# Softmax attention, normalisation, linear-attention layers and a gated mixture of experts

A Trainium2 kernel in raw Bass, and a series of changes to it. Each change is traced through the code, then its result is given.

The attention part walks 16 blocks of eight key tiles, 128 units in all, in 64 runs of two units. TensorE writes score tiles, row maxima and weighted values into PSUM banks; ScalarE walks the list `ST_JOBS` in order, waiting for `st_full` before each job and raising `st_done` after it, and writes the exponentials into the eight-slot `probs` ring. VectorE reduces the maxima of later blocks, GpSimd splits them into two parts and normalises finished blocks, and the sync engine moves the maximum rows. `values` accumulates a block in `PV_BANK` and raises `pv_done` once per unit; `copy_output` moves the block to `o_sb` and raises `o_copied`, which the next block's first `values` waits for. From `FIRST_WIDE`, where no maximum is left to compute, a unit's two scores share one exponential; projection, normalisation, the linear-attention layers and the experts follow.

## The inputs

The reference program's inputs, by name, type and shape:

~~~text
x: float32 [2, 64, 32, 32]
L0_conv_Wq: float32 [64, 64]
L0_conv_bq: float32 [64]
L0_conv_Wk: float32 [64, 64]
L0_conv_bk: float32 [64]
L0_conv_Wv: float32 [64, 64]
L0_conv_bv: float32 [64]
L0_conv_Wo: float32 [64, 64]
L0_conv_bo: float32 [64]
L0_conv_gn_w: float32 [64]
L0_conv_gn_b: float32 [64]
L1_attn_v_matrix: float32 [4, 8, 1, 64, 64]
L1_attn_q_matrix: float32 [4, 8, 1, 64, 64]
L1_ffn_router_w: float32 [64, 8]
L1_ffn_router_b: float32 [8]
L1_ffn_expert_w: float32 [8, 64, 64]
L1_ffn_expert_b: float32 [8, 64]
~~~

## The kernel

This version passes the check below. Parts that the changes do not touch are left out, as marked.

~~~python
from contextlib import ExitStack
from concourse import mybir
ALU = mybir.AluOpType
ACT = mybir.ActivationFunctionType
AX_X = mybir.AxisListType.X
AX_XY = mybir.AxisListType.XY
AX_XYZ = mybir.AxisListType.XYZ
F32 = mybir.dt.float32
F32R = mybir.dt.float32r
BF16 = mybir.dt.bfloat16
U32 = mybir.dt.uint32
P = 128
B = 2
C = 64
N = 1024
H = 8
DH = C // H
NH = 512
HALVES = N // NH
TT = N // P
QB = 256
QT = QB // P
PP = H // 2
BLOCKS = [(b, pp, qh) for b in range(B) for pp in range(PP) for qh in range(HALVES)]
UNITS = TT * len(BLOCKS)
HT = NH // P
VW = 32
LAYERS = 4
NHEAD = 8
E = 8
SCALE = float(DH) ** -0.5
EPS = 1e-5
PARTS = 3
HG = 4
MAX_ROW = 96
SPLIT = 2
OPERAND_LOADS = 10
COMBOS = SPLIT * SPLIT
HEAD_AT = 64
TOP_ROW = COMBOS * DH
HALF_ROWS = 64
SCORE_ROWS = TOP_ROW + SPLIT
CHUNKS = (("q", 0), ("k", 0), ("k", 1), ("q", 1))
BY_POOL_CHUNK = 3
WARM_COLS = 256
SMALL_BANK = 3
TOGETHER = 2
RUNS = UNITS // TOGETHER
RUNS_OF = TT // TOGETHER
PAIRS_OF = 2 * TOGETHER
PHASE = 3
VALUES_LAG = 4
LEAD = TT + 2
CATCH_UP = (0, 1)
FILL_FROM = 7
FILL = 8
DIRECT = 2
NORM_LAG = 3
NORM_AFTER = 5
LAST = len(BLOCKS) - 1
ATTN_T_BANKS = (2, 0, 2)
ST_BANKS = (4, 5, 6)
WIDE_BANKS = (0, 2, 4)
WIDE_SMALL = 6
PV_BANK = 7
P_RING = 8
IN_REST = 11
PROJ_BANKS = (1, 3)
CEN_BANKS = (0, 2, 4, 5)
QUARTER = N // P // 4
LN1_ORDER = (2, 3, 0, 1)
PIECES = ((0, 4), (4, 6), (6, 8))
YT_BANKS = (6, 7, 0, 1)
GT_BANKS = (2, 5)
GB_BANKS = (3, 4, 0, 1, 5)
MOE_BANKS = (6, 7)
OUT_PIECES = ((0, NH), (NH, NH + QB), (NH + QB, N))
GB_LAG = 4
MOE = [(c, b, k) for c in range(2) for k in range(E // 2) for b in range(B)]
BY_POOL = [i for i in range(len(MOE)) if i % 3 == 1]
BY_DVE = [i for i in range(len(MOE)) if i not in BY_POOL]
SCALED = 6
def conv_attn_hybrid_kernel(nc, x, wqk, sel, wv, wo, cols, bv_row, vt, q_pairs, router, expw, expb, rb_row, consts, cbf, ones, out):
    with ExitStack() as ctx:
        def sb(name, shape, dt=F32):
            return ctx.enter_context(nc.sbuf_tensor(name, shape, dt))
        def sem(name):
            return ctx.enter_context(nc.semaphore(name))
        parts_dram = nc.dram_tensor("parts_scratch", (B, SPLIT, P, N), F32, kind="Internal").ap()
        psum = ctx.enter_context(nc.psum_tensor("psum", [P, 8, 512], F32))
# ... lines 91 to 183 left out
            "m_full w_ready u_full u_ready tt_full tt_ready gram_full gram_ready attn2_full t2_ready cen2_full sq2_ready "
            "y_ready yt_full yt_ready logits_read delta_ready exp2_ready gate_zeroed gate_split gt_full "
            "gt0_ready var_ready root_ready rstd_ready gt1_ready gb_full gb_copied scaled_dve scaled_pool moe_done out_done expb_split").split()
        S = {n: sem(n) for n in names}
        ops_in = [sem(f"ops_in{slot}") for slot in range(B * PP)]
        mrow_in = [sem(f"mrow_in{i}") for i in range(2)]
        parts_out = [sem(f"parts_out{b}") for b in range(B)]
        def max_jobs(g):
            start = LEAD + TOGETHER * (g + sum(e < g for e in CATCH_UP))
            return [v for v in range(start, start + TOGETHER * (1 + (g in CATCH_UP))) if v < UNITS]
        def max_of(v):
            blk, k = divmod(v, TT)
            return blk, k // 2, 1 - k % 2
        def scores_of(g):
            a, b = TOGETHER * g, TOGETHER * g + 1
            return [(a, 0), (b, 0), (a, 1), (b, 1)] if max_jobs(g) else [(a, 0), (a, 1), (b, 0), (b, 1)]
        def ends_phase(p):
            return p % PHASE == PHASE - 1
        def phase_end_from(p):
            return p + (PHASE - 1 - p) % PHASE
        FIRST_WIDE = min(g for g in range(RUNS) if not max_jobs(g))
        WIDE_PAIR = PAIRS_OF * FIRST_WIDE
        values_goal, block_done = {}, {}
        goal = 0
        for p in range(PAIRS_OF * RUNS):
            wide = p >= WIDE_PAIR
            if p % PAIRS_OF == PAIRS_OF - 1 if wide else ends_phase(p):
                block_end = 2 * TT * (goal // (2 * TT) + 1)
                goal = max(0, min(block_end, 2 * TOGETHER * (p // PAIRS_OF) if wide else p - VALUES_LAG))
                values_goal[p] = goal
                if goal == block_end:
                    block_done[goal // (2 * TT) - 1] = p
        def rows_pair(blk):
            p = PAIRS_OF * (RUNS_OF * blk - 3) + PAIRS_OF - 1
            return p if p >= WIDE_PAIR else phase_end_from(p)
        def output_pair(blk):
            p = block_done[blk]
            return p + 2 * (PAIRS_OF if p >= WIDE_PAIR else PHASE)
        def small_jobs(p):
            jobs = []
            if p == phase_end_from(PAIRS_OF * (RUNS_OF - 1) - 1):
                jobs.append(("max_r", 1, 0))
            jobs += [("out_t", blk, 0) for blk in block_done if blk < LAST and output_pair(blk) == p]
            jobs += [("max_t", blk, 0) for blk in range(DIRECT, LAST + 1) if rows_pair(blk) == p]
            return jobs
        ST_JOBS = [("max_r", 0, 0)]
        for g in range(RUNS):
            for i in range(PAIRS_OF):
                p = PAIRS_OF * g + i
                if g < FIRST_WIDE:
                    ST_JOBS.append(("scores", *scores_of(g)[i]))
                elif i % 2:
                    ST_JOBS.append(("unit", p // 2, 0))
                if g >= FIRST_WIDE and i < PAIRS_OF - 1:
                    continue
                for e in range(PAIRS_OF * g, p + 1) if g >= FIRST_WIDE else (p,):
                    ST_JOBS += small_jobs(e)
            if g == 0:
                ST_JOBS += [("qk", hf, 0) for hf in range(HALVES)]
        st_index = {job: q for q, job in enumerate(ST_JOBS)}
        first_wide = min(n for kind, n, _ in ST_JOBS if kind == "unit")
        wide_at = st_index["unit", first_wide, 0]
        def st_banks(q):
            kind, n, _ = ST_JOBS[q]
            if kind == "unit":
                bank = WIDE_BANKS[(n - first_wide) % len(WIDE_BANKS)]
                return (bank, bank + 1)
            return (WIDE_SMALL if q > wide_at else ST_BANKS[q % len(ST_BANKS)],)
        def st_before(q):
            return max((p for p in range(q) if set(st_banks(p)) & set(st_banks(q))), default=-1)
        copies_behind = {}
        for blk in range(LAST):
            g, i = divmod(block_done[blk], PAIRS_OF)
            job = ("scores", *scores_of(g)[i]) if g < FIRST_WIDE else ("unit", TOGETHER * g + 1, 0)
            copies_behind[st_index[job]] = blk
        def exp_of(u, h):
            return st_index["unit", u, 0] if u >= first_wide else st_index["scores", u, h]
        block = ctx.enter_context(nc.Block())
        @block.sync
        def _(sp):
            sp.dma_start(x_sb[:, 0:NH], x[:, 0:NH]).then_inc(S["in_x0"], 16)
            sp.dma_start(wqk_sb[:, 0, :], wqk[:, 0, :]).then_inc(S["in_w"], 16)
            sp.dma_start(consts_sb[:, 0, :], consts[:, 0:P]).then_inc(S["in_eye"], 16)
            sp.dma_start(cols_sb[:], cols).then_inc(S["in_cols"], 16)
            sp.dma_start(x_sb[:, NH:], x[:, NH:]).then_inc(S["in_x1"], 16)
            sp.dma_start(wv_sb[:], wv).then_inc(S["in_v"], 16)
            sp.dma_start(bv_sb[:], bv_row).then_inc(S["in_bv"], 16)
            sp.dma_start(wqk_sb[:, 1, :], wqk[:, 1, :]).then_inc(S["in_wqk1"], 16)
            def ones_rows(b):
                sp.wait_ge(S["fill_ready"], 1)
                sp.wait_ge(S["padded"], 2 * (b + 1))
                slots = slice(1, PP) if b == 0 else slice(PP, B * PP)
                for i in range(2):
                    at = HEAD_AT * i + TOP_ROW
                    sp.dma_start(kop[at:at + SPLIT, slots, :].rearrange("p a (c n) -> p (a c) n", n=NH).bitcast(F32),
                                 fill[:, 0:1, :].broadcast_to([SPLIT, HALVES * (slots.stop - slots.start), NH])
                                 ).then_inc(S["in_fill"], 16)
            def store_parts(b):
                sp.wait_ge(S[f"parts{b}"], HALVES)
                for s in range(SPLIT):
                    sp.dma_start(parts_dram[b, s, :, :], part[s][:, b, :]).then_inc(parts_out[b], 16)
            def operands(slot):
                b, pp = divmod(slot, PP)
                sp.wait_ge(parts_out[b], 16 * SPLIT)
                rows = parts_dram[b].rearrange("s (d v) n -> (s d) v n", d=DH)
# ... lines 289 to 296 left out
            def max_rows(i):
                b, pp, qh = BLOCKS[i]
                sp.wait_ge(S["st_done"], st_index["max_t", i, 0] + 1)
                for h in range(2):
                    at = HEAD_AT * h + TOP_ROW
                    sp.dma_start(qop[at:at + SPLIT, b * PP + pp, qh * NH:(qh + 1) * NH].bitcast(F32),
                                 max_row[h * SPLIT * HT:(h + 1) * SPLIT * HT, i % 2, :]).then_inc(mrow_in[i % 2], 16)
# ... lines 304 to 338 left out
        def _(pe):
# ... lines 340 to 343 left out
            def rep_constants():
                pe.wait_ge(S["eye_rep_ready"], 4)
                pe.wait_ge(S["in_cols"], 16)
                for w in range(2):
                    last = nc.tensor.matmul(psum[:, SMALL_BANK, w:w + 1], eye_rep[:, w, :], cols_sb[:, 0:1],
                                            start=True, stop=True, skip_group_check=True)
                last.then_inc(S["small_full"], 1)
# ... lines 351 to 357 left out
            def queries_and_keys(b, hf, bank):
                return nc.tensor.matmul(psum[:, bank, :], wqk_sb[:, b, :], x_sb[:, hf * NH:(hf + 1) * NH],
                                        start=True, stop=True)
            def v_tiles(first):
                c = first // 4
                for t in range(first, first + 2):
                    last = nc.tensor.matmul(psum[:, 6 + c, (t % 4) * P:(t % 4 + 1) * P], x_sb[:, t * P:(t + 1) * P],
                                            wv_sb[:], start=True, stop=True, skip_group_check=True)
                if first % 4 == 2:
                    last.then_inc(S["v_full"], 1)
            def max_half(v, c):
                blk, t, h = max_of(v)
                b, pp, qh = BLOCKS[blk]
                at = slice(HEAD_AT * h, HEAD_AT * h + HALF_ROWS)
                if c == 0:
                    if v >= 2:
                        pe.wait_ge(S["slot_free"], v - 1)
                    if v == 0:
                        pe.wait_ge(S["rep_cols_ready"], 2)
                        pe.wait_ge(S["rep_dve"], 2)
                    if v == TT:
                        pe.wait_ge(S["rep_pool"], 1)
                    if v % (HALVES * TT) == 0 and blk:
                        pe.wait_ge(S["in_fill"], 32 * (b + 1))
                        pe.wait_ge(ops_in[b * PP + pp], 16 * OPERAND_LOADS)
                elif v == 0:
                    pe.wait_ge(S["rep_dve"], 3)
                last = nc.tensor.matmul(psum[:, 2 * (v % 2) + c, :],
                                        qop[at, b * PP + pp, qh * NH + t * P:qh * NH + (t + 1) * P],
                                        kop[at, b * PP + pp, c * NH:(c + 1) * NH], start=True, stop=True)
                if c == HALVES - 1:
                    last.then_inc(S["slot_full"], 1)
            def st_free(job):
                q = st_index[job]
                if st_before(q) >= 0:
                    pe.wait_ge(S["st_done"], st_before(q) + 1)
                return st_banks(q)[0]
            def scores(u, h):
                blk, mt = divmod(u, TT)
                b, pp, qh = BLOCKS[blk]
                if mt == 0:
                    if blk < DIRECT and h == 0:
                        pe.wait_ge(S["first_row_in"], blk + 1)
                    elif blk < DIRECT:
                        pe.wait_ge(S["st_done"], st_index["max_r", blk, 0] + 1)
                    else:
                        pe.wait_ge(mrow_in[blk % 2], 32 * ((blk - DIRECT) // 2 + 1))
                if u == 0 and h == 0:
                    pe.wait_ge(S["v_out"], 1)
                if u < first_wide:
                    bank = st_free(("scores", u, h))
                elif h == 0:
                    bank = st_free(("unit", u, 0))
                    if bank < 4:
                        pe.wait_ge(S["slot_free"], UNITS - (1 - bank // 2))
                else:
                    bank = st_banks(st_index["unit", u, 0])[1]
                at = slice(HEAD_AT * h, HEAD_AT * h + HALF_ROWS)
                last = nc.tensor.matmul(psum[:, bank, :], kop[at, b * PP + pp, mt * P:(mt + 1) * P],
                                        qop[at, b * PP + pp, qh * NH:(qh + 1) * NH],
                                        start=True, stop=True)
                if u < first_wide or h == 1:
                    last.then_inc(S["st_full"], 1)
            def rows_of_max(blk):
                pe.wait_ge(S["max_split"], blk + 1)
                bank = st_free(("max_r", blk, 0))
                for t in range(HT):
                    last = nc.tensor.matmul(psum[:, bank, t * P:(t + 1) * P], max_wide[:, t, :], ident_r[:],
                                            start=True, stop=True, skip_group_check=True)
                last.then_inc(S["st_full"], 1)
            def fill():
                for _ in range(FILL):
                    nc.tensor.matmul(psum[:, ST_BANKS[1], 0:P], idle[:, 0:P], idle[:],
                                     start=True, stop=True, skip_group_check=True)
            def maxima_to_rows(blk):
                pe.wait_ge(S["max_split"], blk + 1)
                bank = st_free(("max_t", blk, 0))
                nc.tensor.transpose(psum[0:SPLIT * 2 * HT, bank, 0:P], max_part[:, blk % 2, :, :, :].rearrange("p h s t -> p (h s t)"),
                                    ident).then_inc(S["st_full"], 1)
            def output_to_tokens(blk, bank):
                pe.wait_ge(S["o_copied"], blk + 1)
                for q in range(QT):
                    last = nc.tensor.transpose(psum[:, bank, q * P:(q + 1) * P],
                                               o_sb[:, blk % 2, q * P:(q + 1) * P], ident)
                return last
            def attn_to_channels(i):
                if i == 0:
                    pe.wait_ge(S["slot_free"], UNITS)
                    pe.wait_ge(S["normed"], LAST)
                else:
                    pe.wait_ge(S["last_normed"], 1)
                    pe.wait_ge(S["attn_t_copied"], i - 1)
                for q, tile in enumerate(range(*PIECES[i])):
                    last = nc.tensor.transpose(psum[:, ATTN_T_BANKS[i], q * P:(q + 1) * P], attn[:, tile, :, :], ident)
                last.then_inc(S["attn_t_full"], 1)
            def values(u, first, end):
                blk, mt = divmod(u, TT)
                b, pp, qh = BLOCKS[blk]
                n = (end - first) * P
                at = first * P
                pe.wait_ge(S["st_done"], max(exp_of(u, h) for h in range(2)) + 1)
                if mt == 0 and blk:
                    pe.wait_ge(S["o_copied"], blk)
                if u == 0:
                    pe.wait_ge(S["v_ready"], 1)
                for y in range(2):
                    for h in range(2):
                        j = 2 * y + h
                        last = nc.tensor.matmul(psum[j * VW:(j + 1) * VW, PV_BANK, at:at + n]
                                                .rearrange("p (x n) -> p x n", x=end - first),
                                                v_aug[:, mt, b, 2 * pp + h, :],
                                                probs[:, u % P_RING, h, :].rearrange("p (x y n) -> p x y n", x=2, y=2)[:, first:end, y, :],
                                                start=mt == 0 and first == 0, stop=mt == TT - 1, skip_group_check=True)
                if end == 2:
                    last.then_inc(S["pv_done"], 1)
            half_units = [0]
            def values_until(n):
                while half_units[0] < n:
                    u, first = divmod(half_units[0], 2)
                    end = 2 if first or half_units[0] + 2 <= n else 1
                    values(u, first, end)
                    half_units[0] += end - first
            def small_work(p):
                for kind, blk, _ in small_jobs(p):
                    if kind == "max_r":
                        rows_of_max(blk)
                    elif kind == "max_t":
                        maxima_to_rows(blk)
                    else:
                        output_to_tokens(blk, st_free((kind, blk, 0))).then_inc(S["st_full"], 1)
            def after_pair(p):
                small_work(p)
                if p in values_goal:
                    values_until(values_goal[p])
            def keep_warm(n, bank):
                for _ in range(n):
                    nc.tensor.matmul(psum[:, bank, 0:WARM_COLS], ident_bf, cbf_sb[:, 1:1 + WARM_COLS // P, :],
                                     start=True, stop=True, skip_group_check=True)
            def project(i):
                first, end = PIECES[i]
                pe.wait_ge(S["attn_t_copied"], i + 1)
                if i == 0:
                    pe.wait_ge(S["in_rest"], 16 * IN_REST)
                    pe.wait_ge(S["in_c"], 16)
                nc.tensor.matmul(psum[:, PROJ_BANKS[first // 4], first % 4 * P:(first % 4 + end - first) * P], wo_sb[:],
                                 attn_t[:, first * P:end * P], start=True, stop=True,
                                 skip_group_check=True).then_inc(S["proj_full"], 1)
            for v in range(LEAD):
                if v in (2, 3):
                    hf = v - 2
                    pe.wait_ge(S["rep_dve"], hf + 1)
                    queries_and_keys(0, hf, 4 + hf).then_inc(S["qk_full"], 1)
                elif 4 <= v < 8:
                    if v == 4:
                        pe.wait_ge(S["in_v"], 16)
                        pe.wait_ge(S["rep_dve"], 3)
                    elif v == 6:
                        pe.wait_ge(S["rep_act"], len(CHUNKS) + 1)
                    v_tiles(2 * (v - 4))
                for c in range(HALVES):
                    max_half(v, c)
                if v == FILL_FROM:
                    pe.wait_ge(S["parts0_in"], 2 * HALVES)
                if FILL_FROM <= v < LEAD - 1:
                    fill()
            rows_of_max(0)
            for g in range(RUNS):
                s = scores_of(g)
                jobs = max_jobs(g)
                p = PAIRS_OF * g
                if jobs:
                    if g == 0:
                        max_half(jobs[0], 0)
                        max_half(jobs[0], 1)
                    scores(*s[0])
                    if g:
                        max_half(jobs[0], 0)
                    after_pair(p)
                    scores(*s[1])
                    if g:
                        max_half(jobs[0], 1)
                    after_pair(p + 1)
                    max_half(jobs[1], 0)
                    scores(*s[2])
                    after_pair(p + 2)
                    max_half(jobs[1], 1)
                    scores(*s[3])
                    after_pair(p + 3)
                    if g == 0:
                        for hf, v in enumerate(jobs[2:]):
                            pe.wait_ge(S["in_wqk1"], 16)
                            queries_and_keys(1, hf, st_free(("qk", hf, 0))).then_inc(S["st_full"], 1)
                            for c in range(HALVES):
                                max_half(v, c)
                    else:
                        for c in range(HALVES):
                            for v in jobs[2:]:
                                max_half(v, c)
                else:
                    for u, h in s:
                        scores(u, h)
                    for i in range(PAIRS_OF):
                        after_pair(p + i)
            values_until(2 * UNITS)
            attn_to_channels(0)
            project(0)
            output_to_tokens(LAST, ATTN_T_BANKS[1]).then_inc(S["last_full"], 1)
            attn_to_channels(1)
            attn_to_channels(2)
            project(1)
            keep_warm(6, PV_BANK)
            project(2)
            nc.tensor.matmul(psum[:, 6, 0:B * E], centre, rw_sb[:], start=True, stop=True).then_inc(S["crw_full"], 1)
            keep_warm(10, PV_BANK)
            pe.wait_ge(S["mean_ready"], 1)
            nc.tensor.matmul(psum[:, 4, 0:1], neg_avg, mean_b[:], start=True, stop=True).then_inc(S["mean_full"], 1)
            keep_warm(7, PV_BANK)
            pe.wait_ge(S["dev_ready"], 1)
            nc.tensor.matmul(psum[:, 5, 0:1], avg, dev[:], start=True, stop=True).then_inc(S["var_full"], 1)
            keep_warm(22, PV_BANK)
            for n, i in enumerate(LN1_ORDER):
# ... lines 579 to 593 left out
            for l in range(LAYERS):
# ... lines 595 to 611 left out
                if l < LAYERS - 1:
                    nc.tensor.matmul(psum[:, 6, 0:P], gram[:], w_l[:], start=True, stop=True).then_inc(S["u_full"], 1)
                    nc.tensor.matmul(psum[:, 7, 0:P], w_l[:], tt_l[:] if l else ident,
                                     start=True, stop=True).then_inc(S["tt_full"], 1)
                    pe.wait_ge(S["u_ready"], l + 1)
                    nc.tensor.matmul(psum[:, 5, 0:P], w_l[:], u_l[:], start=True, stop=True).then_inc(S["gram_full"], 1)
                else:
                    nc.tensor.matmul(psum[:, 7, 0:P], tt_l[:], w_l[:], start=True, stop=True).then_inc(S["tt_full"], 1)
            pe.wait_ge(S["tt_ready"], LAYERS)
# ... lines 621 to 625 left out
            for i in range(4):
                pe.wait_ge(S["t2_ready"], i // 2 + 1 if i < 3 else 3)
                for t in range(QUARTER * i, QUARTER * (i + 1)):
                    last = nc.tensor.matmul(cen2[:, t, 0:P + B * E], t2[:, t * P:(t + 1) * P], cen_rw[:],
# ... lines 630 to 651 left out
            def gates_over_rows(i):
                c, b, k = MOE[i]
                if i < len(GB_BANKS) and GB_BANKS[i] in YT_BANKS:
                    pe.wait_ge(S["yt_ready"], YT_BANKS.index(GB_BANKS[i]) + 1)
                if i < len(GB_BANKS) and GB_BANKS[i] in GT_BANKS:
                    pe.wait_ge(S["gt1_ready"], 1)
                r = i - len(GB_BANKS)
# ... lines 659 to 664 left out
            def expert_bias(c):
                for s in range(3):
                    nc.tensor.matmul(psum[:, MOE_BANKS[c], :], expb_part[:, s, :],
                                     gate_t[:, c * NH:(c + 1) * NH], start=s == 0, stop=False,
                                     skip_group_check=True)
            def experts(first):
                pair = range(first, first + B)
                for r in pair:
                    if r in BY_DVE:
                        pe.wait_ge(S["scaled_dve"], BY_DVE.index(r) + 1)
                    else:
                        pe.wait_ge(S["scaled_pool"], BY_POOL.index(r) + 1)
                for r in pair:
# ... lines 678 to 691 left out
        def _(pool):
# ... lines 693 to 709 left out
            def pad(b):
                slots = slice(1, PP) if b == 0 else slice(PP, B * PP)
                for n, op in enumerate((qop, kop)):
                    nc.gpsimd.memset(op[:, slots, :].bitcast(U32), 0).then_inc(S["padded"], 1)
                    pool.wait_ge(S["padded"], 2 * b + n + 1)
# ... lines 715 to 730 left out
            def link(ins):
                chain[0] += 1
                ins.then_inc(S["pool_chain"], 1)
                pool.wait_ge(S["pool_chain"], chain[0])
            split_done = {}
            def split(first, parts, rest_, last_inc):
                link(nc.gpsimd.tensor_copy(parts[0], first))
                link(nc.gpsimd.tensor_tensor(rest_, first, parts[0], ALU.subtract))
                link(nc.gpsimd.tensor_copy(parts[1], rest_))
                nc.gpsimd.tensor_tensor(parts[2], rest_, parts[1], ALU.subtract).then_inc(S[last_inc], 1)
                split_done[last_inc] = split_done.get(last_inc, 0) + 1
                pool.wait_ge(S[last_inc], split_done[last_inc])
            def normalize(blk):
                b, pp, qh = BLOCKS[blk]
                pool.wait_ge(S["rden_ready"], blk + 1)
                dst = attn[:, qh * HT:(qh + 1) * HT, b, pp * 2 * DH:(pp + 1) * 2 * DH]
                nc.gpsimd.tensor_tensor(dst.rearrange("p t (h d) -> p t h d", h=2),
                                        o_tok[:, blk % 2, :, 0:DH].rearrange("p (t h) d -> p t h d", h=2),
                                        rden[:, blk % 2, :, :].rearrange("p t (h o) -> p t h o", o=1)
                                        .broadcast_to([P, HT, 2, DH]), ALU.mult).then_inc(S["normed"], 1)
            for blk in range(len(BLOCKS)):
# ... lines 752 to 754 left out
                i = blk % 2
                if blk < DIRECT:
                    if blk:
                        pool.wait_ge(S["st_full"], st_index["max_r", blk - 1, 0] + 1)
                    value = negmax[:, i, :].rearrange("p (h t o) -> p h t o", h=2, o=1)
                    wide = max_wide[:].rearrange("p t (h a) -> p h t a", h=2)
                    top = wide[:, :, :, TOP_ROW:TOP_ROW + 1]
                    link(nc.gpsimd.tensor_copy(top, value))
                    nc.gpsimd.tensor_tensor(wide[:, :, :, TOP_ROW + 1:TOP_ROW + 2], value, top.bitcast(F32),
                                            ALU.subtract).then_inc(S["max_split"], 1)
                else:
                    if blk >= DIRECT + 2:
                        pool.wait_ge(S["st_full"], st_index["max_t", blk - 2, 0] + 1)
                    value = negmax[:, i, :].rearrange("p (h t) -> p h t", h=2)
                    top, low = (max_part[:, i, :, k, :] for k in range(SPLIT))
                    link(nc.gpsimd.tensor_copy(top.bitcast(F32R), value))
                    nc.gpsimd.tensor_tensor(low.bitcast(F32R), value, top, ALU.subtract).then_inc(S["max_split"], 1)
                pool.wait_ge(S["max_split"], blk + 1)
                if blk == DIRECT:
                    nc.gpsimd.memset(gate_part[:].bitcast(U32), 0).then_inc(S["gate_zeroed"], 1)
                    pool.wait_ge(S["gate_zeroed"], 1)
                for hf in range(HALVES if blk == 1 else 0):
                    at = slice(hf * NH, (hf + 1) * NH)
                    pool.wait_ge(S["st_done"], st_index["qk", hf, 0] + 1)
                    link(nc.gpsimd.tensor_copy(part[0][:, 1, at].bitcast(F32R), rest[:, 1, at]))
                    nc.gpsimd.tensor_tensor(part[1][:, 1, at].bitcast(F32R), rest[:, 1, at], part[0][:, 1, at],
# ... lines 781 to 784 left out
                if blk == 11:
                    pool.wait_ge(S["in_rest"], 16 * IN_REST)
                    split(expb_sb[:], [expb_part[:, s, :] for s in range(3)], expb_rest[:], "expb_split")
            for blk in range(len(BLOCKS) - NORM_LAG, LAST):
                normalize(blk)
            for n, i in enumerate(BY_POOL):
# ... lines 791 to 800 left out
        def _(act):
# ... lines 802 to 820 left out
            for hf in range(2):
                act.wait_ge(S["v_full"], hf + 1)
                nc.scalar.activation(v_aug[:, 4 * hf:4 * hf + 4, :, :, 0:DH].rearrange("p t b h d -> p t (b h) d"),
                                     psum[:, 6 + hf, :].rearrange("p (t h d) -> p t h d", t=4, d=DH),
                                     ACT.Copy).then_inc(S["v_out"], 1)
            def copy_output(blk):
                act.wait_ge(S["pv_done"], TT * (blk + 1))
                if blk >= 2:
                    act.wait_ge(S["st_full"], st_index["out_t", blk - 2, 0] + 1)
                nc.scalar.activation(o_sb[:, blk % 2, :], psum[:, PV_BANK, 0:QB], ACT.Copy).then_inc(S["o_copied"], 1)
            for q, (kind, n, h) in enumerate(ST_JOBS):
                act.wait_ge(S["st_full"], q + 1)
                bank = st_banks(q)[0]
                if kind == "unit":
                    act.wait_ge(S["pv_done"], n - P_RING + 1)
                    last = nc.scalar.activation(probs[:, n % P_RING, :, :], psum[:, bank:bank + 2, :], ACT.Exp, scale=SCALE)
                elif kind == "scores":
                    if n >= P_RING:
                        act.wait_ge(S["pv_done"], n - P_RING + 1)
                    last = nc.scalar.activation(probs[:, n % P_RING, h, :], psum[:, bank, :], ACT.Exp, scale=SCALE)
                elif kind == "max_r":
                    b, pp, qh = BLOCKS[n]
                    for i in range(2):
                        at = HEAD_AT * i + TOP_ROW
                        last = nc.scalar.activation(qop[at:at + SPLIT, b * PP + pp, qh * NH:(qh + 1) * NH],
                                                    psum[at:at + SPLIT, bank, :], ACT.Copy)
                        if i == 0:
                            last.then_inc(S["first_row_in"], 1)
                elif kind == "max_t":
                    if n >= DIRECT + 2:
                        act.wait_ge(mrow_in[n % 2], 32 * ((n - DIRECT) // 2))
                    last = nc.scalar.activation(max_row[:, n % 2, :], psum[0:SPLIT * 2 * HT, bank, 0:P], ACT.Copy)
                elif kind == "qk":
                    last = nc.scalar.activation(rest[:, 1, n * NH:(n + 1) * NH], psum[:, bank, :], ACT.Identity,
                                                bias=cols_sb[:, 0:1])
                else:
                    if n >= 2:
                        act.wait_ge(S["normed"], n - 1)
                    last = nc.scalar.activation(o_tok[:, n % 2, :, :],
                                                psum[:, bank, 0:QT * P].rearrange("p (a v) -> p a v", v=VW)[:, :, 0:DH + 1],
                                                ACT.Copy)
                last.then_inc(S["st_done"], 1)
                if q in copies_behind:
                    copy_output(copies_behind[q])
            copy_output(LAST)
            nc.scalar.activation(warm[:, 1:2], warm[:, 0:1], ACT.Sqrt).then_inc(S["warm"], 1)
            act.wait_ge(S["crw_full"], 1)
            nc.scalar.activation(cen_rw[:, P:], psum[:, 6, 0:B * E], ACT.Copy).then_inc(S["crw_ready"], 1)
            def roots(i, n):
                act.wait_ge(S["var_ready"], i + 1)
                nc.scalar.activation(root[:, 0:n], var_eps[:, 0:n], ACT.Sqrt).then_inc(S["root_ready"], 1)
            roots(0, 1)
            act.wait_ge(S["aff_ready"], 1)
            nc.scalar.activation(aff[:, 0:NH], psum[:, PROJ_BANKS[0], :], ACT.Identity,
                                 bias=shift[:], scale=gain[:]).then_inc(S["affine_done"], 1)
            for n, i in enumerate(LN1_ORDER):
                act.wait_ge(S["cen1_full"], n + 1)
                nc.scalar.activation(sq[:, QUARTER * i:QUARTER * (i + 1), :],
                                     psum[:, CEN_BANKS[i], 0:QUARTER * P].rearrange("p (t c) -> p t c", c=P),
                                     ACT.Square).then_inc(S["sq1_ready"], 1)
            roots(1, TT * B)
            for c in range(2):
                act.wait_ge(S["zt_full"], c + 1)
                nc.scalar.activation(z_t[:, c * NH:(c + 1) * NH], psum[:, PROJ_BANKS[c], :], ACT.Copy).then_inc(S["zt_ready"], 1)
            for l in range(LAYERS):
# ... lines 886 to 889 left out
                act.wait_ge(S["tt_full"], l + 1)
                nc.scalar.activation(tt_l[:] if l < LAYERS - 1 else tt_f[:], psum[:, 7, 0:P],
                                     ACT.Copy).then_inc(S["tt_ready"], 1)
            for i in range(4):
# ... lines 894 to 907 left out
            for i in range(4):
                c, b = divmod(i, 2)
                act.wait_ge(S["yt_full"], i + 1)
                nc.scalar.activation(yt2[:, b, c * NH:(c + 1) * NH], psum[:, YT_BANKS[i], :],
# ... lines 912 to 922 left out
        def _(dve):
            V = nc.vector
            chain = [0]
            def link(ins):
                chain[0] += 1
                ins.then_inc(S["dve_chain"], 1)
                dve.wait_ge(S["dve_chain"], chain[0])
# ... lines 930 to 956 left out
            for i in range(BY_POOL_CHUNK):
                what, hf = CHUNKS[i]
                w = int(what == "k")
                dve.wait_ge(S["rep_act"], i + 1)
                V.scalar_tensor_tensor(out=(kop if w else qop)[:, 0, hf * NH:(hf + 1) * NH], in0=psum[:, 4 + i, :],
                                       scalar=rep_cols[:, w:w + 1], in1=rep_part[:, i, :], op0=ALU.add,
                                       op1=ALU.add).then_inc(S["rep_dve"], 1)
            def denominators(blk):
                dve.wait_ge(S["st_done"], st_index["out_t", blk, 0] + 1)
                if blk >= 2:
                    dve.wait_ge(S["normed"], blk - 1)
                V.reciprocal(rden[:, blk % 2, :, :].rearrange("p t h -> p (t h)"),
                             o_tok[:, blk % 2, :, DH]).then_inc(S["rden_ready"], 1)
            for v in range(UNITS):
                blk, t, h = max_of(v)
                i, bank = blk % 2, 2 * (v % 2)
                if v % TT == 0 and blk >= 2:
                    dve.wait_ge(S["max_split"], blk - 1)
                dve.wait_ge(S["slot_full"], v + 1)
                V.tensor_reduce(negmax[:, i, h * HT + t:h * HT + t + 1],
                                psum[:, bank:bank + 2, :].rearrange("p a n -> p (a n)"), AX_X, ALU.max,
                                negate=True).then_inc(S["slot_free"], 1)
                if v % TT == NORM_AFTER and blk >= NORM_LAG:
                    denominators(blk - NORM_LAG)
            for blk in range(len(BLOCKS) - NORM_LAG, LAST):
                denominators(blk)
            def project_statistics(i):
# ... lines 984 to 995 left out
            o = psum[:, ATTN_T_BANKS[1], 0:QT * P].rearrange("p (t h v) -> p t h v", t=HT, h=2)
            dve.wait_ge(S["normed"], LAST)
            link(V.reciprocal(rden[:, LAST % 2, :, :], o[:, :, :, DH]))
            V.tensor_tensor(attn[:, qh * HT:(qh + 1) * HT, b, pp * 2 * DH:(pp + 1) * 2 * DH]
# ... lines 1000 to 1012 left out
            def reciprocal_root(i, variance, scale, out, n):
                v, y0, w = var_eps[:, 0:n], root[:, 0:n], newton[:, 0:n]
                V.tensor_scalar(v, variance, scale, EPS, ALU.mult, ALU.add).then_inc(S["var_ready"], 1)
                dve.wait_ge(S["var_ready"], i + 1)
                dve.wait_ge(S["root_ready"], i + 1)
                link(V.reciprocal(y0, y0))
                link(V.tensor_tensor(w, y0, y0, ALU.mult))
                link(V.scalar_tensor_tensor(out=w, in0=w, scalar=-0.5, in1=v, op0=ALU.mult, op1=ALU.mult))
                return V.scalar_tensor_tensor(out=out, in0=w, scalar=1.5, in1=y0, op0=ALU.add, op1=ALU.mult)
# ... lines 1022 to 1027 left out
            def quarter(i):
                return slice(i * QB, (i + 1) * QB)
# ... lines 1030 to 1039 left out
            def token_rstd(norm):
                for n, i in enumerate(LN1_ORDER if norm == 1 else range(4)):
                    dve.wait_ge(S[f"sq{norm}_ready"], n + 1)
                    last = V.tensor_reduce(ssq[:, 4 * i:4 * i + 4],
                                           sq[:, QUARTER * i:QUARTER * (i + 1), :].rearrange("p t (b c) -> p (t b) c", b=B),
                                           AX_X, ALU.add)
                link(last)
                return reciprocal_root(norm, ssq[:], 1.0 / C, rstd[:], TT * B)
# ... lines 1048 to 1076 left out
            def halves(step):
                for c in range(2):
                    dve.wait_ge(S["dve_chain"], chain[0] - 1)
                    chain[0] += 1
                    step(c).then_inc(S["dve_chain"], 1)
            def of(v, c):
                return v[:, c * G8:(c + 1) * G8]
            def over_e(v, c):
                return of(v, c).rearrange("p (a o) -> p a o", o=1).broadcast_to([P, G8, E])
            def over_tokens(v):
                return v[:].rearrange("p (o e) -> p o e", o=1).broadcast_to([P, G8, E])
# ... lines 1088 to 1094 left out
            def one_hot_of_largest(logits, largest, hot):
                halves(lambda c: V.tensor_reduce(of(largest, c), of(logits, c), AX_X, ALU.max))
                halves(lambda c: V.tensor_tensor(of(cand, c), of(logits, c), over_e(largest, c), ALU.is_equal))
                halves(lambda c: V.tensor_tensor(of(cand, c), of(cand, c), over_tokens(weight_sb), ALU.mult))
                halves(lambda c: V.tensor_reduce(of(pick, c), of(cand, c), AX_X, ALU.max))
                halves(lambda c: V.tensor_tensor(of(hot, c), over_tokens(weight_sb), over_e(pick, c), ALU.is_equal))
# ... lines 1101 to 1112 left out
            def by_tile(v, c):
                return of(v, c).rearrange("p (t b) e -> p t (b e)", b=B)
            def gp(s, c):
                return gate_part[:, c * TT // 2:(c + 1) * TT // 2, s * B * E:(s + 1) * B * E]
# ... lines 1117 to 1139 left out
def kernel(**inputs):
# ... lines 1141 to 1145 left out
    def diag(a, n=B):
        out = np.zeros((n * a.shape[0], n * a.shape[1]), a.dtype)
        for i in range(n):
            out[i * a.shape[0]:(i + 1) * a.shape[0], i * a.shape[1]:(i + 1) * a.shape[1]] = a
        return out
    x = get["x"].reshape(P, N)
    def by_channel(q, k):
        return np.stack([q, k]).reshape(2, H, DH, -1).transpose(2, 0, 1, 3).reshape(P, -1)
# ... lines 1154 to 1157 left out
    cols = np.stack([by_channel(get["bq"], get["bk"])[:, 0]] + [np.tile(get[n], B) for n in ("bo", "gn_w", "gn_b")], 1)
    bv_row = np.broadcast_to(np.tile(get["bv"], B), (P, P))
    v, q = get["attn_v_matrix"][:, :, 0], get["attn_q_matrix"][:, :, 0]
    by_parity = v.reshape(LAYERS, NHEAD // 2, 2, C, C)
    vt = np.tile(by_parity.transpose(4, 0, 2, 1, 3).reshape(C, LAYERS, 2, NHEAD // 2 * C), (B, 1, 1, 1))
# ... lines 1163 to 1166 left out
    expb[:3 * B * E] = np.tile(diag(get["ffn_expert_b"]), (3, 1))
# ... lines 1168 to 1172 left out
    consts = np.concatenate([eye, centre, -avg, avg, diag(np.ones((C, C), f32)), eye * (N * NHEAD),
                             np.broadcast_to(np.arange(E, 0, -1, dtype=f32), (P, E)), np.tile(np.eye(C, dtype=f32), (B, 1))], 1)
# ... lines 1175 to 1192 left out
    for name, a in dict(x=x, wqk=wqk, sel=take.astype(bf), wv=diag(get["Wv"].T.copy()), wo=diag(get["Wo"].T.copy()), cols=cols, bv_row=bv_row, vt=vt,
# ... lines 1194 to 1197 left out
        args.append(nc.dram_tensor(f"in_{name}", a.shape, mybir.dt.from_np(a.dtype), kind="ExternalInput").ap())
    args.append(nc.dram_tensor("out", (P, N), F32, kind="ExternalOutput").ap())
# ... lines 1200 to 1203 left out
~~~

## The check

Each version is built for the chip and then run in the instruction-level simulator with its race detector on. The run must end, and the outputs must be finite and agree with the reference within bounds. A version can fail by a data race (a PSUM bank conflict among them), a semaphore race, a deadlock, NaN or inf, wrong values, a read of memory that it has not written, or a refusal by the build. The simulator fills memory that was never written with NaN and refuses most reads of bytes that still belong to an earlier tile.

## Change 1, to the kernel above

~~~diff
--- before.py
+++ after.py
@@ -524,7 +524,6 @@
             for g in range(RUNS):
                 s = scores_of(g)
                 jobs = max_jobs(g)
-                p = PAIRS_OF * g
                 if jobs:
                     if g == 0:
                         max_half(jobs[0], 0)
~~~

The change deletes `p = PAIRS_OF * g` from the TensorE loop over `RUNS`, leaving the later uses of `p` in that loop as they are. Two things are to be checked: whether the `p` passed to `after_pair` still resolves to the first pair of run `g`, and whether `small_work` and `values_until` still issue their matmuls in the order `ST_JOBS` and `st_done` assume.

`_(pe)` is nested in the kernel function, whose `ST_JOBS` loop runs `p = PAIRS_OF * g + i` and ends with g = 63 and i = 3. With no assignment in the run loop, `p` is read from there: it is 255 in every run, where run 0 needs 0.

In run 0 TensorE has issued `rows_of_max(0)` and `scores(0, 0)`, two increments of `st_full`, when it calls `after_pair(255)`. `small_jobs(255)` is empty, since the last `max_t` is at pair 231 and the last `out_t` at 251. `values_goal[255]` is 4 * 63 = 252, so `values_until(252)` begins with unit 0, which waits for `exp_of(0, 1)`. `ST_JOBS` opens with `max_r` 0 and scores (0,0), (1,0), (0,1); that index is 3, so the wait is for `st_done` of 4.

ScalarE finishes two jobs, raises `st_done` to 2 and waits for `st_full` of 3. The third increment belongs to `scores(1, 0)`, which stands behind the `values` wait on TensorE. Each engine waits for the other.

Verdict: it deadlocks.

Result: the version deadlocked.

~~~text
DeadlockException: Deadlock detected!
simulate(): machine quiescent with 22 timeline(s) still parked — deadlock:
  core 0 I-2321: parked on SemWait { wait: SyncWait { sync_type: semaphore, id: 137, ant_name: Some("slot_free"), wait_mode: sem_ge_imm, wait_value: Some(16), wait_reg: None }, receive_overhead_ns: 8 }
  core 0 I-2514: parked on SemWait { wait: SyncWait { sync_type: semaphore, id: 138, ant_name: Some("st_full"), wait_mode: sem_ge_imm, wait_value: Some(3), wait_reg: None }, receive_overhead_ns: 8 }
  core 0 I-2516: parked on DeviceAcquire { device: Engine { engine: Activation, component: WAIT_STAGE }, role: OTHER, parts: DeviceParts { mask: 65535, mode: 0 } }
  core 0 I-2518: parked on DeviceAcquire { device: Engine { engine: Activation, component: WAIT_STAGE }, role: OTHER, parts: DeviceParts { mask: 65535, mode: 0 } }
[cut]
~~~

## Change 2, to the kernel above

This one passes the check and is taken as given; later changes start from it.

~~~diff
--- before.py
+++ after.py
@@ -199,32 +199,25 @@
             return [(a, 0), (b, 0), (a, 1), (b, 1)] if max_jobs(g) else [(a, 0), (a, 1), (b, 0), (b, 1)]
         def ends_phase(p):
             return p % PHASE == PHASE - 1
+        def half_units_after(p):
+            n = max(0, p - VALUES_LAG)
+            block_end = n - n % (2 * TT)
+            return block_end if block_end > max(0, p - PHASE - VALUES_LAG) else n
         def phase_end_from(p):
             return p + (PHASE - 1 - p) % PHASE
+        def pair_of_values(blk):
+            return phase_end_from(2 * TT * (blk + 1) + VALUES_LAG)
+        rows_at = {phase_end_from(PAIRS_OF * (RUNS_OF * blk - 3) + PAIRS_OF - 1): blk for blk in range(DIRECT, LAST + 1)}
+        output_at = {pair_of_values(blk) + 2 * PHASE: blk for blk in range(LAST)}
         FIRST_WIDE = min(g for g in range(RUNS) if not max_jobs(g))
-        WIDE_PAIR = PAIRS_OF * FIRST_WIDE
-        values_goal, block_done = {}, {}
-        goal = 0
-        for p in range(PAIRS_OF * RUNS):
-            wide = p >= WIDE_PAIR
-            if p % PAIRS_OF == PAIRS_OF - 1 if wide else ends_phase(p):
-                block_end = 2 * TT * (goal // (2 * TT) + 1)
-                goal = max(0, min(block_end, 2 * TOGETHER * (p // PAIRS_OF) if wide else p - VALUES_LAG))
-                values_goal[p] = goal
-                if goal == block_end:
-                    block_done[goal // (2 * TT) - 1] = p
-        def rows_pair(blk):
-            p = PAIRS_OF * (RUNS_OF * blk - 3) + PAIRS_OF - 1
-            return p if p >= WIDE_PAIR else phase_end_from(p)
-        def output_pair(blk):
-            p = block_done[blk]
-            return p + 2 * (PAIRS_OF if p >= WIDE_PAIR else PHASE)
         def small_jobs(p):
             jobs = []
             if p == phase_end_from(PAIRS_OF * (RUNS_OF - 1) - 1):
                 jobs.append(("max_r", 1, 0))
-            jobs += [("out_t", blk, 0) for blk in block_done if blk < LAST and output_pair(blk) == p]
-            jobs += [("max_t", blk, 0) for blk in range(DIRECT, LAST + 1) if rows_pair(blk) == p]
+            if p in output_at:
+                jobs.append(("out_t", output_at[p], 0))
+            if p in rows_at:
+                jobs.append(("max_t", rows_at[p], 0))
             return jobs
         ST_JOBS = [("max_r", 0, 0)]
         for g in range(RUNS):
@@ -253,9 +246,11 @@
             return max((p for p in range(q) if set(st_banks(p)) & set(st_banks(q))), default=-1)
         copies_behind = {}
         for blk in range(LAST):
-            g, i = divmod(block_done[blk], PAIRS_OF)
-            job = ("scores", *scores_of(g)[i]) if g < FIRST_WIDE else ("unit", TOGETHER * g + 1, 0)
-            copies_behind[st_index[job]] = blk
+            u, h = divmod(pair_of_values(blk), 2)
+            g = pair_of_values(blk) // PAIRS_OF
+            last_exp = (max(st_index["scores", *scores_of(g)[i]] for i in range(pair_of_values(blk) % PAIRS_OF + 1))
+                        if g < FIRST_WIDE else st_index["unit", TOGETHER * g + 1, 0])
+            copies_behind.setdefault(last_exp, []).append(blk)
         def exp_of(u, h):
             return st_index["unit", u, 0] if u >= first_wide else st_index["scores", u, h]
         block = ctx.enter_context(nc.Block())
@@ -487,8 +482,8 @@
                         output_to_tokens(blk, st_free((kind, blk, 0))).then_inc(S["st_full"], 1)
             def after_pair(p):
                 small_work(p)
-                if p in values_goal:
-                    values_until(values_goal[p])
+                if ends_phase(p):
+                    values_until(half_units_after(p))
             def keep_warm(n, bank):
                 for _ in range(n):
                     nc.tensor.matmul(psum[:, bank, 0:WARM_COLS], ident_bf, cbf_sb[:, 1:1 + WARM_COLS // P, :],
@@ -557,7 +552,8 @@
                     for u, h in s:
                         scores(u, h)
                     for i in range(PAIRS_OF):
-                        after_pair(p + i)
+                        small_work(p + i)
+                    values_until(2 * TOGETHER * g)
             values_until(2 * UNITS)
             attn_to_channels(0)
             project(0)
@@ -860,8 +856,8 @@
                                                 psum[:, bank, 0:QT * P].rearrange("p (a v) -> p a v", v=VW)[:, :, 0:DH + 1],
                                                 ACT.Copy)
                 last.then_inc(S["st_done"], 1)
-                if q in copies_behind:
-                    copy_output(copies_behind[q])
+                for blk in copies_behind.get(q, ()):
+                    copy_output(blk)
             copy_output(LAST)
             nc.scalar.activation(warm[:, 1:2], warm[:, 0:1], ACT.Sqrt).then_inc(S["warm"], 1)
             act.wait_ge(S["crw_full"], 1)
~~~

## Change 3, on top of change 2

~~~diff
--- before.py
+++ after.py
@@ -519,7 +519,6 @@
             for g in range(RUNS):
                 s = scores_of(g)
                 jobs = max_jobs(g)
-                p = PAIRS_OF * g
                 if jobs:
                     if g == 0:
                         max_half(jobs[0], 0)
~~~

The change removes the assignment `p = PAIRS_OF * g` from the TensorE loop over runs, while `after_pair` and `small_work` there still take `p`. Two things are to be checked: whether the name `p` in that loop still denotes the first pair of run `g`, and whether the TensorE sequence of `st_full` increments still matches `ST_JOBS` as ScalarE walks it.

In the run loop `p` has no assignment left, so Python takes it from the enclosing kernel function. There `p = PAIRS_OF * g + i`, in the `ST_JOBS` loop, last ran with g = 63 and i = 3. Run 0 therefore calls `after_pair` with 255, then 256, then 257, where it should pass 0, 1, 2.

The first two calls do nothing: `rows_at` ends at 233, `output_at` at 251, and neither 255 nor 256 ends a phase. Up to the third call TensorE has issued `max_r` 0 and scores (0,0), (1,0), (0,1), which is `ST_JOBS` order and makes `st_full` 4. But 257 % 3 is 2, and `half_units_after(257)` is 253, because the block end 240 is not above 250. So `values_until(253)` comes before `scores(1, 1)`.

Unit 0 needs `st_done` of 4, which ScalarE supplies from the four jobs. Unit 1 needs the exponential of (1,1), index 4, so `st_done` of 5. ScalarE waits for `st_full` of 5, and that increment belongs to `scores(1, 1)`, queued behind the `values` wait on TensorE. Neither can advance.

Verdict: it deadlocks.

Result: the version deadlocked.

~~~text
DeadlockException: Deadlock detected!
simulate(): machine quiescent with 57 timeline(s) still parked — deadlock:
  core 0 I-2326: parked on SemWait { wait: SyncWait { sync_type: semaphore, id: 137, ant_name: Some("slot_free"), wait_mode: sem_ge_imm, wait_value: Some(16), wait_reg: None }, receive_overhead_ns: 8 }
  core 0 I-2523: parked on SemWait { wait: SyncWait { sync_type: semaphore, id: 138, ant_name: Some("st_full"), wait_mode: sem_ge_imm, wait_value: Some(5), wait_reg: None }, receive_overhead_ns: 8 }
  core 0 I-2525: parked on DeviceAcquire { device: Engine { engine: Activation, component: WAIT_STAGE }, role: OTHER, parts: DeviceParts { mask: 65535, mode: 0 } }
  core 0 I-2527: parked on DeviceAcquire { device: Engine { engine: Activation, component: WAIT_STAGE }, role: OTHER, parts: DeviceParts { mask: 65535, mode: 0 } }
[cut]
~~~

## Change 4, on top of change 2

~~~diff
--- before.py
+++ after.py
@@ -200,9 +200,7 @@
         def ends_phase(p):
             return p % PHASE == PHASE - 1
         def half_units_after(p):
-            n = max(0, p - VALUES_LAG)
-            block_end = n - n % (2 * TT)
-            return block_end if block_end > max(0, p - PHASE - VALUES_LAG) else n
+            return max(0, p - VALUES_LAG)
         def phase_end_from(p):
             return p + (PHASE - 1 - p) % PHASE
         def pair_of_values(blk):
~~~

The change makes `half_units_after` return `max(0, p - VALUES_LAG)` always, so a `values_until` call no longer stops at a block's end. Two things are to be checked: whether the `o_copied` wait in `values` at `mt == 0` can be met by a `copy_output` whose `st_full` and `pv_done` are already issued, and whether `PV_BANK` is overwritten only after `o_sb` has received the previous block.

`pair_of_values(blk)` is the first phase end at or after 16 * (blk + 1) + 4, so there `p - VALUES_LAG` passes the block end by 0, 1 or 2 half units. At pair 38 the count goes from 31 to 34: the rest of unit 15, making `pv_done` 16, then unit 16, which waits for `o_copied` of 2. `copy_output(1)` follows the exponential of (18,1), whose score TensorE issues just before `after_pair(38)`. That exponential needs `pv_done` of 11 and the copy 16, both ahead of the wait. Later copies also need `out_t` of blk - 2, issued more than 20 pairs earlier.

The `o_copied` wait is placed by `mt == 0`, so it precedes a half unit too, and the increment is attached to the copy that reads `PV_BANK`. At pair 53 the goal is 49: `values(24, 0, 1)` writes columns 0 to 127 and leaves `pv_done` at 24. The Trainium skill's PSUM page says a first matmul clears the written bits of the whole bank in its quadrants, so the second half, with `start` false, overwrites the old block.

Verdict: it passes the check.

Result: the version passed the check.
